# A change to a kernel

A Trainium2 kernel in raw Bass. Each change is traced through the code before it is run; then its result is given, and at the end why.

## The inputs

From the reference program:

~~~python
kernel_name = 'mk_seq_postln_d4_jaxref_r8_9bddb6'
~~~

The reference program's inputs, by name, type and shape:

~~~text
L0_attn_x: float32 [4, 512, 128]
L0_attn_W_attn: float32 [128, 384]
L0_attn_b_attn: float32 [384]
L0_attn_W_proj: float32 [128, 128]
L0_attn_b_proj: float32 [128]
L0_ffn_wqkv: float32 [2, 128, 1536]
L0_ffn_q_scale: float32 [2, 64]
L0_ffn_k_scale: float32 [2, 64]
L0_ffn_wo: float32 [2, 512, 128]
L0_ffn_ln_g: float32 [2, 128]
L0_ffn_ln_b: float32 [2, 128]
L0_ffn_w1: float32 [2, 128, 682]
L0_ffn_b1: float32 [2, 682]
L0_ffn_w2: float32 [2, 341, 128]
L0_ffn_b2: float32 [2, 128]
L1_attn_Wq: float32 [128, 128]
L1_attn_Wk: float32 [128, 128]
L1_attn_Wv: float32 [128, 128]
L1_attn_u: float32 [16, 8]
L1_attn_v: float32 [16, 8]
L1_attn_Wo: float32 [128, 128]
L1_attn_bo: float32 [128]
L1_ffn_Wg: float32 [8, 128]
L1_ffn_W1: float32 [8, 256, 128]
L1_ffn_W2: float32 [8, 256, 128]
L1_ffn_W3: float32 [8, 128, 256]
L2_attn_Wq: float32 [128, 128]
L2_attn_bq: float32 [128]
L2_attn_Wk: float32 [128, 128]
L2_attn_bk: float32 [128]
L2_attn_Wv: float32 [128, 128]
L2_attn_bv: float32 [128]
L2_attn_Wo: float32 [128, 128]
L2_attn_bo: float32 [128]
L2_ffn_w1_w: float32 [512, 128]
L2_ffn_w1_s: float32 [512]
L2_ffn_w2_w: float32 [512, 128]
L2_ffn_w2_s: float32 [512]
L2_ffn_h1_w: float32 [512, 512]
L2_ffn_h1_s: float32 [512]
L2_ffn_h2_w: float32 [512, 512]
L2_ffn_h2_s: float32 [512]
L2_ffn_w3_w: float32 [128, 512]
L2_ffn_w3_s: float32 [128]
L3_attn_Wq: float32 [1024, 128]
L3_attn_Wk: float32 [1024, 128]
L3_attn_Wv: float32 [1024, 128]
L3_attn_Wo: float32 [128, 1024]
L3_attn_bo: float32 [128]
L3_attn_rel_k_table: float32 [33, 64]
L3_attn_rel_v_table: float32 [33, 64]
L3_ffn_w_gate: float32 [16, 128]
L3_ffn_w1_e: float32 [16, 64, 128]
L3_ffn_w3_e: float32 [16, 64, 128]
L3_ffn_w2_e: float32 [16, 128, 64]
L3_ffn_w1_s: float32 [128, 128]
L3_ffn_w3_s: float32 [128, 128]
L3_ffn_w2_s: float32 [128, 128]
~~~

## The kernel

This version passes the check below. Parts that the changes do not touch are left out, as marked.

~~~python
import numpy as np
import concourse.bass as bass
from concourse import mybir
F32 = mybir.dt.float32
BF = mybir.dt.bfloat16
U32 = mybir.dt.uint32
ALU = mybir.AluOpType
ACT = mybir.ActivationFunctionType
AX = mybir.AxisListType.X
NB, NT, T = 4, 4, 512
NEG = -1e30
R8 = 1 / float(np.sqrt(np.float32(8.0)))
# ... lines 13 to 31 left out
    at, out = 0, {}
# ... lines 33 to 50 left out
    ca, sa = np.concatenate([cos, cos], 1), np.concatenate([-sin, sin], 1)
# ... lines 52 to 91 left out
    for n, sp in enumerate(parts(slopes)):
        al[2 * n], al[2 * n + 1] = sp[:, None], sp[:, None]
        ar[2 * n], ar[2 * n + 1] = 256 * (jj // 256), jj % 256
    for n, sp in enumerate(parts(-(slopes[:, None] * jj[None].astype(f)))):
# ... lines 96 to 126 left out
    wq, wk = v["L1_attn_Wq"], v["L1_attn_Wk"]
# ... lines 128 to 176 left out
        src = cb if r == "cb" else o
# ... lines 178 to 185 left out
        self.sem, self.name, self.per = sem, name, per
        self.begin = {k: base + per * i for i, k in enumerate(keys)}
    def at(self, key, part=None):
        if key not in self.begin:
# ... lines 190 to 194 left out
    def wait_ge(self, signal, *key, part=None):
        value = signal.at(key, part) if signal else 0
        if value and self.seen.get(signal.name, 0) < value:
            self.engine.wait_ge(signal.sem, value)
            self.seen[signal.name] = value
class Turns:
    def __init__(self, plan, n, freed_by):
        self.slot, self.before = {}, {}
        held, i = [(None,)] * n, 0
        for step in plan:
            if step[0] in freed_by:
                self.slot[step], self.before[step] = i % n, held[i % n]
                by = freed_by[step[0]]
                held[i % n] = (by, *step[1:]) if isinstance(by, Signal) else by(*step[1:])
                i += 1
    def freed(self, *step):
        return self.before[step]
class Core:
    def __init__(self, nc, A, out):
# ... lines 214 to 216 left out
        sb = lambda n, s, d=F32: self.enter(nc.sbuf_tensor(n, s, d))
# ... lines 218 to 221 left out
        self.XT = sb("XT", [128, NB, 516])
        self.XK = sb("XK", [128, NB, T])
        self.YB = sb("YB", [128, 2, T])
        self.ST = sb("ST", [128, 2, 64])
        self.words = 28100
        self.AR = sb("AR", [128, self.words])
        self.PS = self.enter(nc.psum_tensor("PS", [128, 8, 512], F32))
        self.bank = [self.PS[:, i, :] for i in range(8)]
        self.W = {}
# ... lines 231 to 278 left out
def normalise_vector(e, w, vs, ss, key, y, st, dst):
    for q in range(NT):
        i = e.bn_stats(st[:, 6 * q:6 * q + 6], y[:, 128 * q:128 * q + 128])
    i.then_inc(vs.sem, 1)
    at = vs.per - 5
    w.wait_ge(vs, *key, part=at + 1)
    for q in range(NT):
        i = e.bn_aggr(st[:, 24 + 2 * q:26 + 2 * q], st[:, 6 * q:6 * q + 6])
    i.then_inc(vs.sem, 1)
    w.wait_ge(vs, *key, part=at + 2)
    e.tensor_scalar_add(st[:, 32:36], st[:, 25:32:2], 1e-5).then_inc(vs.sem, 1)
    w.wait_ge(ss, *key)
    e.reciprocal(st[:, 40:44], st[:, 36:40]).then_inc(vs.sem, 1)
    w.wait_ge(vs, *key, part=at + 4)
    for q in range(NT):
        i = e.tensor_scalar(dst[:, 128 * q:128 * q + 128], y[:, 128 * q:128 * q + 128],
                            st[:, 24 + 2 * q:25 + 2 * q], st[:, 40 + q:41 + q], ALU.subtract, ALU.mult)
    i.then_inc(vs.sem, 1)
def normalise_scalar(e, w, vs, ss, key, st):
    w.wait_ge(vs, *key, part=vs.per - 2)
    e.activation(st[:, 36:40], st[:, 32:36], ACT.Sqrt).then_inc(ss.sem, 1)
# ... lines 300 to 305 left out
        self.C = C
        self.plan = [("pad",)] + [("turn", b) for b in range(NB)]
        self.parts = {"t": {"turn": 1}, "v": {"pad": 1, "turn": 1}}
        self.S = C.flags(self.plan, self.parts)
# ... lines 310 to 316 left out
        C, S = self.C, self.S
# ... lines 318 to 326 left out
        C, load = self.C, self.load
# ... lines 328 to 332 left out
class Paired:
    def __init__(self, C, kind):
        self.C, self.kind = C, kind
        nc, W = C.nc, C.W
        C.used = 0
# ... lines 338 to 341 left out
        self.PARTS = [bf(128, 768, 3) for _ in range(2)]
        self.FT, self.RST = [cv(128, 512) for _ in range(2)], [cv(128, 512) for _ in range(2)]
# ... lines 344 to 346 left out
        self.MB, self.MR = [bf(16, 192, 3) for _ in range(2)], cv(16, 128)
        self.OG = [[cv(128, 512) for _ in range(4)] for _ in range(2)]
        self.on, self.OT, self.RD = cv(128, 512), cv(128, 512), cv(128, 4, 16)
# ... lines 350 to 357 left out
        self.plan = self.order()
# ... lines 359 to 366 left out
        S = self.S = C.flags(self.plan, self.parts)
# ... lines 368 to 375 left out
        splits = [s for s in self.plan if s[0] in ("sa", "sb")]
        freed = {k: S[n] for k, n in (("sa", "v_sa"), ("sb", "g_sb"))}
        stored = lambda b, x: (S["y_store", x], b)
        self.ft, self.rst = Turns(splits, 2, freed), Turns(splits, 2, freed)
        self.pt = Turns(splits, 2, {"sa": stored, "sb": stored})
        self.slots = Turns(self.plan, 3, {"scores": S["v_scores"], "turned": S["s_turned"]})
        self.seven = Turns(self.plan, 1, {"lin": S["v_lin"], "rows": S["s_rows"], "value": S["v_value"], "piece": S["v_piece"],
                                          "proj": S["v_proj"], "turnx": S["s_turnx"]})
    def order(self):
        D, N = 12, 80
        plan, post = [("init",)], []
        def split(b, x):
            return [("lin", b, x), ("sb" if b else "sa", b, x)]
        plan += split(0, 1) + split(0, 0) + [("fetch", k) for k in range(4)]
        for t in range(N + D + 3):
            m = t - D
            b, at = t // 20, t % 20
# ... lines 393 to 423 left out
        for step in self.plan:
            if step[0] in self.parts["t"]:
                self.on_tensor(e, w, step)
    def on_tensor(self, e, w, step):
        C, S, W, M0 = self.C, self.S, self.C.W, self.M0
        kind, key = step[0], step[1:]
        b7, b6 = C.bank[7], C.bank[6]
        if kind in self.seven_kinds:
# ... lines 432 to 453 left out
            e.transpose(b7[0:16, 0:128], self.NM[k % 2].rearrange("p r a q -> p (r a q)"), C.ident).then_inc(S["t_rows"].sem, 1)
# ... lines 455 to 471 left out
        elif kind == "group":
# ... lines 473 to 479 left out
            for j in range(4):
                r, p = j // 2, j % 2
                at, a = ((5 * k + p, 0), (5 * k + 2 + p, 128), (5 * k + 4, 256 * p), (5 * k + 2 + p, 0))[kb]
# ... lines 483 to 501 left out
            i.then_inc(S["t_proj"].sem, 1)
# ... lines 503 to 505 left out
            i.then_inc(S["t_proj"].sem, 1)
# ... lines 507 to 510 left out
    seven_kinds = ("lin", "rows", "value", "piece", "proj", "turnx")
    def vector(self, e, w):
        for step in self.plan:
            if step[0] in self.parts["v"]:
                self.on_vector(e, w, step)
    def on_vector(self, e, w, step):
        C, S = self.C, self.S
        kind, key = step[0], step[1:]
        b7 = C.bank[7]
# ... lines 520 to 528 left out
        elif kind == "lin":
            b, x = key
            sp = ("sb" if b else "sa", b, x)
# ... lines 532 to 543 left out
            e.tensor_tensor(r, self.FT[self.ft.slot[step]], p[:, 0, :], ALU.subtract).then_inc(S["v_sa"].sem, 1)
            w.wait_ge(S["s_sa"], *key)
            e.tensor_tensor(p[:, 2, :], r, p[:, 1, :], ALU.subtract).then_inc(S["v_sa"].sem, 1)
        elif kind == "scores":
            k, f = key[0] // 5, key[0] % 5
            s = self.slots.slot[step]
            nm, src = self.NM[k % 2], C.PS[:, 2 * s:2 * s + 2, :]
# ... lines 551 to 560 left out
        elif kind == "value":
            b, = key
            dst, src = self.VP[b % 2].rearrange("p (k h) c -> p k h c", k=4), b7.rearrange("p (k h c) -> p k h c", k=4, h=16)
# ... lines 564 to 568 left out
            i.then_inc(S["v_value"].sem, 1)
        elif kind == "piece":
            b, q = key
            vp, rq = S["v_piece"], self.RD[:, q, :]
            o4 = b7.rearrange("p (h c) -> p h c", h=16)
# ... lines 574 to 584 left out
            e.tensor_tensor(y, y, b7, ALU.add).then_inc(S["v_proj"].sem, 1)
# ... lines 586 to 590 left out
        for step in self.plan:
# ... lines 592 to 594 left out
        C, S = self.C, self.S
        kind, key = step[0], step[1:]
        b7, b6 = C.bank[7], C.bank[6]
# ... lines 598 to 601 left out
            e.activation(p[:, 0, :], self.FT[self.ft.slot[step]], ACT.Copy).then_inc(S["s_sa"].sem, 1)
            w.wait_ge(S["v_sa"], *key, part=1)
            e.activation(p[:, 1, :], r, ACT.Copy).then_inc(S["s_sa"].sem, 1)
# ... lines 605 to 608 left out
            e.activation(self.MF[k % 2], b7[0:16, 0:128], ACT.Copy).then_inc(S["s_rows"].sem, 1)
# ... lines 610 to 626 left out
            e.activation(self.OT, b7, ACT.Copy).then_inc(S["s_proj"].sem, 1)
# ... lines 628 to 632 left out
            e.activation(C.XT[:, b, 0:512], b7, ACT.Copy).then_inc(S["s_turnx"].sem, 1)
    def gpsimd(self, e, w):
        for step in self.plan:
            if step[0] in self.parts["g"]:
                self.on_gpsimd(e, w, step)
    def on_gpsimd(self, e, w, step):
        C, S = self.C, self.S
        kind, key = step[0], step[1:]
# ... lines 641 to 643 left out
            i.then_inc(S["g_init"].sem, 1)
# ... lines 645 to 676 left out
        elif kind == "proj":
            b, = key
            w.wait_ge(S["v_fin"], b - 2)
            e.tensor_tensor(C.YB[:, b % 2, :].rearrange("p (q c) -> p q c", q=4), C.XK[:, b, :].rearrange("p (q c) -> p q c", q=4),
                            self.bo.unsqueeze(1).broadcast_to((128, 4, 128)), ALU.add).then_inc(S["g_proj"].sem, 1)
    def sync(self, e, w, weights):
        C, S = self.C, self.S
        for step in self.plan:
            kind, key = step[0], step[1:]
            if kind == "init" and self.kind == 2:
                w.wait_ge(S["g_init"])
                for _, KS in self.CK:
                    for r in range(2):
                        e.dma_start(KS[64 * r + 48:64 * r + 57], C.A["ar"].unsqueeze(1).broadcast_to((9, 2, 512))).then_inc(S["y_ar"].sem, 16)
            elif kind == "weights":
                weights(e, w)
            elif kind in ("sa", "sb"):
                b, x = key
                p, st = self.PARTS[self.pt.slot[step]], S["y_store", x]
# ... lines 696 to 698 left out
                w.wait_ge(S["v_sa" if kind == "sa" else "g_sb"], *key)
                if x:
                    e.dma_start(z[:, 0:3, :], p[:, 0:3, :]).then_inc(st.sem, 16)
                    e.dma_start(z[:, 3:5, :], p[:, 0:2, :]).then_inc(st.sem, 16)
                    e.dma_start(z[:, 5:6, :], p[:, 0:1, :]).then_inc(st.sem, 16)
                else:
                    for n, a, c in ((0, 0, 3), (1, 3, 2), (2, 5, 1)):
                        e.dma_start(z[:, a:a + c, :], p[:, n:n + 1, :].broadcast_to((128, c, 512))).then_inc(st.sem, 16)
            elif kind == "fetch":
# ... lines 708 to 710 left out
                w.wait_ge(S["g_init"])
                w.wait_ge(S["y_ar"])
                w.wait_ge(S["t_turned"], 5 * (k - 5) + 4)
                for x in (1, 0):
                    z = self.SP[b % 2][x].rearrange("(r i) -> r i", r=48)
                    w.wait_ge(S["y_store", x], b)
# ... lines 717 to 733 left out
class Shifted:
    FIRST = (((0, 3, 0),), ((0, 2, 0), (0, 0, 384)), ((0, 1, 0), (1, 2, 256)), ((1, 0, 0),), ((1, 1, 0), (1, 3, 384)))
    SECOND = (((0, 0, 0),), ((0, 1, 0), (1, 0, 384)), ((0, 2, 0), (1, 1, 256)), ((1, 3, 0),), ((1, 2, 0), (0, 3, 384)))
    def __init__(self, C):
        self.C = C
        W = C.W
        C.used = 0
# ... lines 741 to 750 left out
        self.PARTS = [cv(128, 768).bitcast(BF).rearrange("p (a i) -> p a i", a=3) for _ in range(2)]
        self.FT, self.RST, self.LO = [cv(128, 512) for _ in range(2)], [cv(128, 512) for _ in range(2)], cv(128, 512)
        self.vp = cv(128, 64, 32)
        self.PT = [cv(128, 2, 512) for _ in range(6)]
        self.MB = [cv(48, 64).bitcast(BF) for _ in range(2)]
        self.MP, self.MR = [cv(128, 24).bitcast(BF).rearrange("p (a r) -> p a r", a=3) for _ in range(2)], cv(128, 16)
        self.OG = [cv(128, 512) for _ in range(4)]
        self.on, self.OT = cv(128, 512), cv(128, 512)
        self.NMS, self.NMX = [cv(128, 4, 8) for _ in range(2)], [cv(128, 16, 4) for _ in range(2)]
        self.RD, self.QKV = cv(128, 4, 16), cv(128, 4, 128)
        self.TMP = cv(128, 512)
        self.SUP, self.VS = [cv(128, 4, 16) for _ in range(2)], [cv(128, 4, 128) for _ in range(2)]
        self.LASTROW = cv(128, 16)
        self.SP = [[[C.dram(f"SP{i}{gi}{x}", (6 * 128 * 512,), BF) for x in range(3)] for gi in range(2)] for i in range(2)]
        self.ZM = [C.dram(f"ZM{i}", (3 * 16 * 128,), BF) for i in range(2)]
# ... lines 766 to 776 stand in the diff
        for x in range(3):
            for gi in range(2):
                S["y_store", gi, x] = C.flag(f"y_store{3 * gi + x}", [(b,) for b in range(NB)], 48)
        for r in range(4):
            S["y_fetch", r] = C.flag(f"y_fetch{r}", [(k,) for k in range(r, 16, 4)], 48)
        for r in range(2):
# ... lines 783 to 811 stand in the diff
            if 0 <= m < N and m % 40 == 3:
                plan.append(("value", m // 40))
            if 0 <= m < N:
# ... lines 815 to 824 stand in the diff
                if g == 4:
# ... lines 826 to 847 stand in the diff
                self.on_tensor(e, w, step)
    def on_tensor(self, e, w, step):
# ... lines 850 to 879 stand in the diff
                for up, q, a in self.FIRST[f]:
                    lo, hi = (128 * q, 512) if up else (0, 128 * q + 128)
                    e.matmul(o[:, a:a + hi - lo], QS[0:96, up, j, 128 * q:128 * q + 128], KS[0:96, j, lo:hi], start=True, stop=False)
                    if up:
                        m = 128 if q == 3 else 256
                        i = e.matmul(o[:, a:a + m], W["idb"], self.upcor[:, 0:m], start=False, stop=True)
# ... lines 886 to 897 stand in the diff
            s = self.slots.slot[step]
            w.wait_ge(S["y_rows", k % 2], k)
            w.wait_ge(*self.slots.freed(*step))
            for r in range(2):
                j = 2 * pr + r
                for up, kb, a in self.SECOND[g]:
                    lo, hi = (0, 128 * kb + 128) if up else (128 * kb, 512)
# ... lines 905 to 907 left out
        elif kind == "group":
            k, g = key
            b = k // 4
            if g == 0:
                w.wait_ge(S["s_take"], k - 1)
                w.wait_ge(S["v_value"], b)
# ... lines 914 to 920 left out
        elif kind == "value":
            b, = key
            for k in range(4):
                i = e.matmul(b7[:, 128 * k:128 * k + 128], C.XT[:, b, 128 * k:128 * k + 128], self.wv, start=True, stop=True)
            i.then_inc(S["t_value"].sem, 1)
        elif kind == "piece":
            b, q = key
            w.wait_ge(S["s_take"], 4 * b + 3)
# ... lines 929 to 941 stand in the diff
        elif kind == "turnx":
            b, = key
            w.wait_ge(S["v_fin"], b)
            turn_tensor(e, C, b, b7).then_inc(S["t_turnx"].sem, 1)
    @property
    def upcor(self):
        at = offsets("cb")[0]
        return self.C.CB[:, at["up"][0]:at["cor"][1]]
    def vector(self, e, w):
        for step in self.plan:
            if step[0] in self.parts["v"]:
                self.on_vector(e, w, step)
    def on_vector(self, e, w, step):
        C, S, W = self.C, self.S, self.C.W
        kind, key = step[0], step[1:]
        b7 = C.bank[7]
        if kind == "init":
# ... lines 959 to 962 left out
            for _, KS in self.CK:
# ... lines 964 to 1004 stand in the diff
            k, f, pr = key[0] // 10, key[0] // 2 % 5, key[0] % 2
            s = self.slots.slot[step]
            nm, src = self.NMS[k % 2][:, 2 * pr:2 * pr + 2, :], C.PS[:, 2 * s:2 * s + 2, :]
            w.wait_ge(S["v_rows"], k - 2, part=1)
            w.wait_ge(S["t_scores"], *key)
            if f == 2:
                i = e.tensor_reduce(nm[:, :, 1:7:5], src.rearrange("p r (x j) -> p r x j", x=2), AX, ALU.max, negate=True)
            else:
                for up, q, a in self.FIRST[f]:
                    wd = 512 - 128 * q if up else 128 * q + 128
                    i = e.tensor_reduce(nm[:, :, 4 * up + q:4 * up + q + 1], src[:, :, a:a + wd], AX, ALU.max, negate=True)
            i.then_inc(S["v_scores"].sem, 1)
        elif kind == "rows":
            k, = key
            b, c = k // 4, k % 4
            vr, nm = S["v_rows"], self.NMS[k % 2]
# ... lines 1021 to 1027 stand in the diff
            e.scalar_tensor_tensor(o, sup, -1.0, o, ALU.mult, ALU.min).then_inc(vr.sem, 1)
        elif kind == "value":
# ... lines 1030 to 1033 left out
            e.tensor_copy(self.vp.rearrange("p (k h) c -> p k h c", k=4)[:, :, :, 0:8],
                          b7.rearrange("p (k h c) -> p k h c", k=4, h=16)).then_inc(S["v_value"].sem, 1)
        elif kind == "first":
            b, = key
            sup = self.SUP[b % 2]
            w.wait_ge(S["v_rows"], 4 * b + 3)
            e.tensor_tensor(sup, sup, self.NMX[b % 2].rearrange("p h q -> p q h"), ALU.add).then_inc(S["v_first"].sem, 1)
        elif kind == "piece":
            self.piece_vector(e, w, *key)
        elif kind == "proj":
            b, = key
            y = C.YB[:, b % 2, :]
# ... lines 1046 to 1055 stand in the diff
            w.wait_ge(S["v_lk"], b, gi)
        elif x == 1:
# ... lines 1058 to 1087 stand in the diff
        o4 = b7.rearrange("p (h c) -> p h c", h=16)
        src, dn = o4[:, :, 0:8], o4[:, :, 8]
        dst = self.on[:, 128 * q:128 * q + 128].rearrange("p (h c) -> p h c", h=16)
        rq = self.RD[:, q, :]
        w.wait_ge(S["t_piece"], b, q)
# ... lines 1093 to 1106 stand in the diff
            if step[0] in self.parts["s"]:
                self.on_scalar(e, w, step)
    def on_scalar(self, e, w, step):
        C, S = self.C, self.S
# ... lines 1111 to 1128 stand in the diff
            w.wait_ge(S["t_group"], (m - 6) // 10, (m - 6) // 2 % 5)
            w.wait_ge(S["t_turned"], m)
            e.activation(self.PT[m % 6], C.PS[:, 2 * s:2 * s + 2, :], ACT.Exp).then_inc(S["s_turned"].sem, 1)
        elif kind == "take":
# ... lines 1133 to 1135 left out
            e.activation(self.OG[k % 4], b6, ACT.Copy).then_inc(S["s_take"].sem, 1)
        elif kind == "first":
# ... lines 1138 to 1150 stand in the diff
            e.activation(C.XT[:, b, 0:512], b7, ACT.Copy).then_inc(S["s_turnx"].sem, 1)
    def gpsimd(self, e, w):
        for step in self.plan:
            if step[0] in self.parts["g"]:
                self.on_gpsimd(e, w, step)
    def on_gpsimd(self, e, w, step):
        C, S = self.C, self.S
        kind, key = step[0], step[1:]
        if kind == "init":
            e.memset(self.LASTROW, 0.0).then_inc(S["g_init"].sem, 1)
            w.wait_ge(S["g_init"], part=1)
            e.affine_select(out=self.LASTROW, in_=self.LASTROW, compare_op=ALU.not_equal, fill=NEG,
# ... lines 1163 to 1179 stand in the diff
            e.tensor_copy(p[:, 1, :], r).then_inc(gs.sem, 1)
            w.wait_ge(gs, *key, part=3)
            e.tensor_tensor(p[:, 2, :], r, p[:, 1, :], ALU.subtract).then_inc(gs.sem, 1)
        elif kind == "rows":
            k, = key
            b, c = k // 4, k % 4
# ... lines 1186 to 1192 stand in the diff
            w.wait_ge(gr, k, part=2)
            e.tensor_copy(mp[:, 1, :], self.MR).then_inc(gr.sem, 1)
            w.wait_ge(gr, k, part=3)
            e.tensor_tensor(mp[:, 2, :], self.MR, mp[:, 1, :], ALU.subtract).then_inc(gr.sem, 1)
        elif kind == "turned":
# ... lines 1198 to 1209 left out
        elif kind == "proj":
            b, = key
            w.wait_ge(S["v_fin"], b - 2)
            e.tensor_tensor(C.YB[:, b % 2, :].rearrange("p (q c) -> p q c", q=4), C.XK[:, b, :].rearrange("p (q c) -> p q c", q=4),
                            self.bo.unsqueeze(1).broadcast_to((128, 4, 128)), ALU.add).then_inc(S["g_proj"].sem, 1)
    def sync(self, e, w, weights):
        S = self.S
        for step in self.plan:
# ... lines 1218 to 1231 stand in the diff
                    e.dma_start(z[:, 5:6, :], p[:, 0:1, :]).then_inc(st.sem, 16)
                else:
                    for n, a, c in ((0, 0, 3), (1, 3, 2), (2, 5, 1)):
                        e.dma_start(z[:, a:a + c, :], p[:, n:n + 1, :].broadcast_to((128, c, 512))).then_inc(st.sem, 16)
            elif kind == "fetch":
                k, = key
                b, gi, c0 = k // 4, k // 2 % 2, k % 2
                QS, KS = self.CK[k % 4]
                w.wait_ge(S["t_turned"], 10 * (k - 4) + 9)
                for x in range(3):
                    src = self.SP[b % 2][gi][x].rearrange("(r i) -> r i", r=96)[:, 2048 * c0:2048 * c0 + 2048]
# ... lines 1243 to 1253 stand in the diff
                    e.dma_start(QS[96:99, x, :, :].rearrange("p h i -> p (h i)"), z.rearrange("(a i) -> a i", a=3)).then_inc(S["y_rows", k % 2].sem, 16)
class Local:
    def __init__(self, C):
        self.C = C
        C.used = 0
# ... lines 1259 to 1269 left out
        self.O, self.OT = [rc(4160 + 512 * i, 512) for i in range(2)], [rc(5184, 512), cv(128, 512)]
        self.plan = self.order()
# ... lines 1272 to 1280 left out
        S = self.S = C.flags(self.plan, self.parts)
# ... lines 1282 to 1287 left out
    def order(self):
        N, plan, work = 32, [("init",), ("tabs",)], []
# ... lines 1290 to 1303 left out
        for n in range(N + 2):
# ... lines 1305 to 1334 left out
            if n >= 2 and n % 4 == 1:
                L, at = n // 4 - 1, 2 * n
# ... lines 1337 to 1349 left out
        for at, L, steps in work:
# ... lines 1351 to 1359 left out
        for step in self.plan:
            if step[0] in self.parts["t"]:
                self.on_tensor(e, w, step)
    def on_tensor(self, e, w, step):
        C, S, W = self.C, self.S, self.C.W
        kind, key = step[0], step[1:]
# ... lines 1366 to 1368 left out
        if step in self.ring.slot:
            o = C.bank[2 + self.ring.slot[step]]
            w.wait_ge(*self.ring.freed(*step))
        if kind in ("proj", "v"):
# ... lines 1373 to 1375 left out
                     start=True, stop=True).then_inc(S["t_" + kind].sem, 1)
        elif kind in ("turnq", "turnk"):
# ... lines 1378 to 1381 left out
            i.then_inc(S["t_" + kind].sem, 1)
# ... lines 1383 to 1402 left out
            i.then_inc(S["t_flip"].sem, 1)
        elif kind == "av":
            PT = self.PT[n % 2]
# ... lines 1406 to 1419 left out
            i.then_inc(S["t_ot"].sem, 1)
# ... lines 1421 to 1426 left out
        elif kind in ("mid", "five"):
            L = n
# ... lines 1429 to 1434 left out
            i.then_inc(S["t_" + kind].sem, 1)
        elif kind in ("one", "two"):
            L = n
            w.wait_ge(S["s_mid" if kind == "one" else "v_ln"], L)
            for q in range(NT):
                src = self.HT[:, L % NB, 64 + 128 * q:192 + 128 * q] if kind == "one" else self.GLS[:, 0, 128 * q:128 * q + 128]
                i = e.transpose(o[:, 128 * q:128 * q + 128], src, C.ident)
            i.then_inc(S["t_" + kind].sem, 1)
        elif kind in ("hg", "ha"):
# ... lines 1444 to 1447 left out
        elif kind == "four":
            L = n
# ... lines 1450 to 1459 left out
        for step in self.plan:
            if step[0] in self.parts["v"]:
                self.on_vector(e, w, step)
    def on_vector(self, e, w, step):
        C, S, W, X1 = self.C, self.S, self.C.W, self.X1
# ... lines 1465 to 1494 left out
        elif kind == "norm":
            L = n
# ... lines 1497 to 1535 left out
        elif kind == "two":
            L = n
# ... lines 1538 to 1547 left out
        elif kind == "four":
            L = n
# ... lines 1550 to 1632 left out
    def on_gpsimd(self, e, w, step):
# ... lines 1634 to 1638 left out
        elif kind == "tabs":
            for l in (0, 1):
                for i, (a, x) in enumerate((("rqa", "qs"), ("rqb", "qss"), ("rka", "ks"), ("rkb", "kss"))):
                    last = e.tensor_tensor(self.TB[l][i], W[a].rearrange("p (t d) -> p t d", t=4),
# ... lines 1643 to 1657 left out
    def sync(self, e, w, weights):
        S = self.S
        for step in self.plan:
            if step[0] == "even":
# ... lines 1662 to 1665 left out
                src = self.VO[(n - 1) % 4] if n % 4 else self.VO[n % 4]
# ... lines 1667 to 1682 left out
class Experts:
# ... lines 1684 to 1701 left out
    def order(self):
        gate = lambda b: [("gate1", b), ("gate2", b), ("gate3", b)]
        plan, todo = gate(0), []
        for n in range(self.N + 2):
            if n < self.N:
                plan.append(("hidden", n))
                if n % 16 == 3 and n // 16 + 1 < NB:
                    todo = gate(n // 16 + 1)
# ... lines 1710 to 1754 left out
    def vector(self, e, w):
        C, S, W = self.C, self.S, self.C.W
        for step in self.plan:
# ... lines 1758 to 1796 left out
            elif kind == "outward":
# ... lines 1798 to 1800 left out
                src = y if ex else C.XK[:, b, :]
# ... lines 1802 to 2665 left out
~~~

## The check

Each version is built for the chip and then run in the instruction-level simulator with its race detector on. The run must end, and the outputs must be finite and agree with the reference within bounds. A version can fail by a data race, a semaphore race, a deadlock, NaN or inf, wrong values, a read of memory that it has not written, or a refusal by the build. The simulator fills memory that was never written with NaN and refuses most reads of bytes that still belong to an earlier tile. The race detector takes semaphore waits and drains, with what follows from them, as order. Queue order serves between TensorE's matmuls and transposes, except in the row-tile case below; on another engine it does not order a compute instruction's write after an earlier compute instruction's read, whatever the distance. It also counts as data races, when nothing orders them, two engines on one PSUM bank and 32-partition quadrant, reads included; two matmuls from different row tiles of one tiling mode into one bank and quadrant; and two Pool instructions in which different Q7 cores both read or both write the same 16 partitions, the cores being counted from each operand's start partition. A wait on an engine's compute instruction covers its earlier compute instructions. Most reads of SBUF or PSUM bytes last written under another tensor's name are refused, padding included.

## Change 1, to the kernel above

~~~diff
--- before.py
+++ after.py
@@ -766,11 +766,11 @@
         self.wv, self.wo, self.bo = W["Wv1"], W["Wo1"], W["bo1"]
         self.plan = self.order()
         self.parts = {
-            "t": {"lk": 1, "ls": 1, "lw": 1, "beside": 3, "scores": 1, "rows": 1, "turned": 1, "group": 1, "value": 1, "piece": 1,
-                  "proj": 2, "turnx": 1},
-            "v": {"init": 3, "lk": 1, "ls": 1, "lw": 1, "lu": 1, "sa": 2, "beside": 7, "scores": 1, "rows": 2, "value": 1, "first": 1,
-                  "piece": 4, "proj": 1, "fin": 5},
-            "s": {"sa": 2, "rows": 1, "turned": 1, "take": 1, "first": 1, "proj": 1, "fin": 1, "turnx": 1},
+            "t": {"lk": 1, "ls": 1, "lw": 1, "beside": 1, "scores": 1, "flip": 1, "turned": 1, "group": 1, "value": 1, "piece": 1,
+                  "ot": 1, "proj": 1, "turnx": 1},
+            "v": {"init": 3, "lk": 1, "ls": 1, "lw": 1, "lu": 1, "sa": 1, "beside": 4, "scores": 1, "rows": 2, "value": 1, "first": 1,
+                  "piece": 4, "proj": 1, "ln": 3, "fin": 2},
+            "s": {"sa": 1, "flip": 1, "turned": 1, "take": 1, "first": 1, "ot": 1, "ln": 1, "turnx": 1},
             "g": {"init": 2, "lw": 1, "sb": 4, "rows": 4, "turned": 1, "proj": 1},
         }
         S = self.S = C.flags(self.plan, self.parts)
@@ -783,29 +783,27 @@
             S["y_rows", r] = C.flag(f"y_back{r}", [(k,) for k in range(r, 16, 2)], 32)
         S["y_out"] = C.flag("y_out", [(k,) for k in range(16)], 16)
         stored = lambda b, gi, x: (S["y_store", gi, x], b)
-        splits = [s for s in self.plan if s[0] in ("sa", "sb")]
-        freed = {k: S[n] for k, n in (("sa", "v_sa"), ("sb", "g_sb"))}
-        self.ft = Turns([s for s in splits if s[3] != 1], 2, freed)
-        self.rst = Turns(splits, 2, freed)
-        self.pt = Turns(splits, 2, {"sa": stored, "sb": stored})
+        splits = [("split", *s[1:4]) for s in self.plan if s[0] == "sb" or s[0] == "sa" and s[4] == 0]
+        self.ft = Turns([s for s in splits if s[3] != 1], 2, {"split": self.done})
+        self.rst = Turns(splits, 2, {"split": self.done})
+        self.pt = Turns(splits, 2, {"split": stored})
         self.slots = Turns(self.plan, 3, {"scores": S["v_scores"], "turned": S["s_turned"]})
-        self.seven = Turns(self.plan, 1, {"lk": S["v_lk"], "ls": S["v_ls"], "lw": S["v_lw"], "beside": S["v_beside"], "rows": S["s_rows"],
-                                          "value": S["v_value"], "piece": S["v_piece"], "proj": S["v_proj"], "turnx": S["s_turnx"]})
+        ahead = {"lk": S["v_lk"], "ls": S["v_ls"], "lw": S["v_lw"]}
+        first = [s for s in self.plan if s[0] in ahead and s[1:3] == (0, 0)]
+        self.early = Turns(first, 6, ahead)
+        self.seven = Turns([s for s in self.plan if s not in first], 1, {
+            **ahead, "beside": S["v_beside"], "flip": S["s_flip"], "value": S["v_value"], "piece": S["v_piece"], "ot": S["s_ot"],
+            "proj": S["v_proj"], "turnx": S["s_turnx"]})
     def order(self):
-        D, N = 18, 160
-        plan, post, todo = [("init",)], [], []
-        def ahead(b):
-            out, sp = [], "sb" if b else "sa"
-            for gi in range(2):
-                out += [[("lk", b, gi), (sp, b, gi, 0)], [("ls", b, gi, 0)], [("lw", b, gi, 0), (sp, b, gi, 1)],
-                        [("ls", b, gi, 1)], [("lw", b, gi, 1), ("lu", b, gi), (sp, b, gi, 2)]]
-            return out
-        begin = ahead(0)
-        for i, x in enumerate(begin):
-            plan += x
-            if i % 5 == 4:
-                plan += [("fetch", 2 * (i // 5)), ("fetch", 2 * (i // 5) + 1)]
-        plan.append(("beside", 0))
+        D, N = 20, 160
+        post, todo = [], []
+        sa = lambda x, p: ("sa", 0, 0, x, p)
+        plan = [("init",), ("lk", 0, 0), ("ls", 0, 0, 0), sa(0, 0), ("lw", 0, 0, 0), sa(0, 1), ("ls", 0, 0, 1), sa(1, 0),
+                ("lw", 0, 0, 1), sa(1, 1), ("lu", 0, 0), sa(2, 0), sa(2, 1), ("fetch", 0), ("fetch", 1)]
+        def ahead(b, gi):
+            return [[("lk", b, gi), ("sb", b, gi, 0)], [("ls", b, gi, 0)], [("lw", b, gi, 0), ("sb", b, gi, 1)],
+                    [("ls", b, gi, 1)], [("lw", b, gi, 1)], [("lu", b, gi), ("sb", b, gi, 2)]]
+        beside = lambda b: [[("beside", b, x)] for x in range(3)]
         for t in range(N + D + 5):
             m = t - D
             b, at = t // 40, t % 40
@@ -815,10 +813,12 @@
                 plan.append(("turned", m))
             if t < N:
                 plan.append(("scores", t))
-            if t == 8:
+            if t == 20:
                 plan.append(("weights",))
-            if at == 0:
-                todo = ahead(b + 1) if b + 1 < NB else []
+            if t == 0:
+                todo = ahead(0, 1) + [[("fetch", 2), ("fetch", 3)]] + beside(0)
+            if at == 2 and b + 1 < NB:
+                todo += ahead(b + 1, 0) + ahead(b + 1, 1) + beside(b + 1)
             if m >= 4 and m % 2 == 0 and m < N + 4:
                 k, g = (m - 4) // 10, (m - 4) // 2 % 5
                 plan.append(("group", k, g))
@@ -826,22 +826,23 @@
                     plan.append(("take", k))
                     if k % 4 == 3:
                         post += [[("first", k // 4)]] + [[("piece", k // 4, q)] for q in range(NT)]
-                        post += [[(s, k // 4)] for s in ("proj", "fin", "turnx")]
+                        post += [[(s, k // 4)] for s in ("ot", "proj", "ln", "fin", "turnx")]
             if 10 <= t < N + 10 and t % 10 == 2:
                 plan.append(("rows", t // 10 - 1))
-            if t % 2 == 1:
-                if todo:
+            if 10 <= t < N + 10 and t % 10 == 6:
+                plan.append(("flip", t // 10 - 1))
+            elif t % 10 in (0, 1, 3, 5, 7, 8, 9) or t < 11:
+                if post:
+                    plan += post.pop(0)
+                elif todo:
                     plan += todo.pop(0)
-                elif post:
-                    plan += post.pop(0)
-                if at == 39 and b + 1 < NB:
-                    plan.append(("beside", b + 1))
             if 0 <= m < N and m % 10 == 9 and m // 10 + 4 < 16:
                 plan.append(("fetch", m // 10 + 4))
         for x in post:
             plan += x
         return plan
-    seven_kinds = ("lk", "ls", "lw", "beside", "rows", "value", "piece", "proj", "turnx")
+    def linear(self, *step):
+        return self.C.bank[self.early.slot[step] if step in self.early.slot else 7]
     def tensor(self, e, w):
         for step in self.plan:
             if step[0] in self.parts["t"]:
@@ -850,30 +851,30 @@
         C, S, W = self.C, self.S, self.C.W
         kind, key = step[0], step[1:]
         b7, b6 = C.bank[7], C.bank[6]
-        if kind in self.seven_kinds:
+        if step in self.seven.before:
             w.wait_ge(*self.seven.freed(*step))
         if kind == "lk":
             b, gi = key
-            e.matmul(b7, W["WkX"][:, 128 * gi:128 * gi + 128], C.XT[:, b, 0:512], start=True, stop=True).then_inc(S["t_lk"].sem, 1)
+            e.matmul(self.linear(*step), W["WkX"][:, 128 * gi:128 * gi + 128], C.XT[:, b, 0:512], start=True,
+                     stop=True).then_inc(S["t_lk"].sem, 1)
         elif kind in ("ls", "lw"):
             b, gi, up = key
             wq = W["WqX" if kind == "ls" else "WqS"][:, 128 * gi:128 * gi + 128]
-            e.matmul(b7, wq, C.XT[:, b, up:512 + up], start=True, stop=True).then_inc(S["t_" + kind].sem, 1)
+            e.matmul(self.linear(*step), wq, C.XT[:, b, up:512 + up], start=True, stop=True).then_inc(S["t_" + kind].sem, 1)
         elif kind == "beside":
-            b, = key
+            b, part = key
             qn = W["WqX"].rearrange("p (g c) -> p g c", g=2)[:, :, 0:64]
             kn = W["WkX"].rearrange("p (g c) -> p g c", g=2)[:, :, 0:64]
-            for part, (o, x) in enumerate(((0, qn), (1, kn), (1, self.wv))):
-                if part:
-                    w.wait_ge(S["v_beside"], b, part=(1, 2)[part - 1])
-                for k in range(4):
-                    i = e.matmul(b7[:, 128 * k:128 * k + 128], C.XT[:, b, 128 * k + o:128 * k + 128 + o], x, start=True, stop=True)
-                i.then_inc(S["t_beside"].sem, 1)
+            o, x = ((0, qn), (1, kn), (1, self.wv))[part]
+            for k in range(4):
+                i = e.matmul(b7[:, 128 * k:128 * k + 128], C.XT[:, b, 128 * k + o:128 * k + 128 + o], x, start=True, stop=True)
+            i.then_inc(S["t_beside"].sem, 1)
         elif kind == "scores":
             k, f, pr = key[0] // 10, key[0] // 2 % 5, key[0] % 2
             QS, KS = self.CK[k % 4]
             s = self.slots.slot[step]
             w.wait_ge(S["y_fetch", k % 4], k)
+            w.wait_ge(S["v_lw"], 0, 0, 1)
             w.wait_ge(*self.slots.freed(*step))
             for r in range(2):
                 o, j = C.bank[2 * s + r], 2 * pr + r
@@ -886,12 +887,11 @@
                     else:
                         i = e.matmul(o[:, a + hi - 128:a + hi], W["idb"], W["cau"], start=False, stop=True)
             i.then_inc(S["t_scores"].sem, 1)
-        elif kind == "rows":
+        elif kind == "flip":
             k, = key
-            b, c = k // 4, k % 4
             w.wait_ge(S["g_rows"], k)
             e.matmul(b7[0:48, 0:128], self.MP[k % 2].rearrange("p a r -> p (a r)"), W["idb"], start=True,
-                     stop=True).then_inc(S["t_rows"].sem, 1)
+                     stop=True).then_inc(S["t_flip"].sem, 1)
         elif kind == "turned":
             k, g, pr = key[0] // 10, key[0] // 2 % 5, key[0] % 2
             QS, KS = self.CK[k % 4]
@@ -929,13 +929,15 @@
             for c in range(4):
                 i = e.transpose(b7[:, 128 * c:128 * c + 128], self.OG[c][:, 128 * q:128 * q + 128], C.ident)
             i.then_inc(S["t_piece"].sem, 1)
-        elif kind == "proj":
+        elif kind == "ot":
             b, = key
             w.wait_ge(S["v_piece"], b, 3)
             for q in range(NT):
                 i = e.transpose(b7[:, 128 * q:128 * q + 128], self.on[:, 128 * q:128 * q + 128], C.ident)
-            i.then_inc(S["t_proj"].sem, 1)
-            w.wait_ge(S["s_proj"], b)
+            i.then_inc(S["t_ot"].sem, 1)
+        elif kind == "proj":
+            b, = key
+            w.wait_ge(S["s_ot"], b)
             for q in range(NT):
                 i = e.matmul(b7[:, 128 * q:128 * q + 128], self.OT[:, 128 * q:128 * q + 128], self.wo, start=True, stop=True)
             i.then_inc(S["t_proj"].sem, 1)
@@ -964,41 +966,41 @@
                 i = e.memset(KS[96:99, :, :], 1.0)
             i.then_inc(vi.sem, 1)
         elif kind == "lk":
-            b, gi = key
-            sp = ("sb" if b else "sa", b, gi, 0)
+            sp = ("split", *key, 0)
             w.wait_ge(*self.ft.freed(*sp))
-            w.wait_ge(S["t_lk"], b, gi)
-            e.tensor_tensor(self.FT[self.ft.slot[sp]], b7, W["Tk"], ALU.add).then_inc(S["v_lk"].sem, 1)
+            w.wait_ge(S["t_lk"], *key)
+            e.tensor_tensor(self.FT[self.ft.slot[sp]], self.linear(*step), W["Tk"], ALU.add).then_inc(S["v_lk"].sem, 1)
         elif kind == "ls":
             b, gi, up = key
-            sp = ("sb" if b else "sa", b, gi, 2)
+            sp = ("split", b, gi, 2)
             f = self.FT[self.ft.slot[sp]] if up else self.LO
             if up:
                 w.wait_ge(*self.ft.freed(*sp))
-            elif gi or b:
-                pb, pg = (b, gi - 1) if gi else (b - 1, 1)
-                w.wait_ge(S["g_sb" if pb else "v_sa"], pb, pg, 1)
+            elif b + gi:
+                pb, pg = (b, 0) if gi else (b - 1, 1)
+                w.wait_ge(*self.done(pb, pg, 1))
                 w.wait_ge(S["v_lu"], pb, pg)
             w.wait_ge(S["t_ls"], *key)
-            e.scalar_tensor_tensor(f, b7, W["uvX"][:, gi:gi + 1], W["Cu" if up else "Cl"], ALU.add, ALU.mult).then_inc(S["v_ls"].sem, 1)
+            e.scalar_tensor_tensor(f, self.linear(*step), W["uvX"][:, gi:gi + 1], W["Cu" if up else "Cl"], ALU.add,
+                                   ALU.mult).then_inc(S["v_ls"].sem, 1)
         elif kind == "lw":
             b, gi, up = key
             w.wait_ge(S["g_lw"], *((b, gi, 0) if up else (b, 0, 1) if gi else (b - 1, 1, 1)))
             w.wait_ge(S["t_lw"], *key)
-            e.scalar_tensor_tensor(self.TMP, b7, W["uvS"][:, gi:gi + 1], W["Su" if up else "Sl"], ALU.add, ALU.mult).then_inc(S["v_lw"].sem, 1)
+            e.scalar_tensor_tensor(self.TMP, self.linear(*step), W["uvS"][:, gi:gi + 1], W["Su" if up else "Sl"], ALU.add,
+                                   ALU.mult).then_inc(S["v_lw"].sem, 1)
         elif kind == "lu":
-            b, gi = key
-            f = self.FT[self.ft.slot["sb" if b else "sa", b, gi, 2]]
-            w.wait_ge(S["g_lw"], b, gi, 1)
+            f = self.FT[self.ft.slot[("split", *key, 2)]]
+            w.wait_ge(S["g_lw"], *key, 1)
             e.scalar_tensor_tensor(f, self.LO, W["acm"], f, ALU.mult, ALU.add).then_inc(S["v_lu"].sem, 1)
         elif kind == "sa":
-            p, r = self.PARTS[self.pt.slot[step]], self.RST[self.rst.slot[step]]
-            src = self.LO if step[3] == 1 else self.FT[self.ft.slot[step]]
-            w.wait_ge(S["s_sa"], *key, part=1)
-            w.wait_ge(*self.rst.freed(*step))
-            e.tensor_tensor(r, src, p[:, 0, :], ALU.subtract).then_inc(S["v_sa"].sem, 1)
+            src, p, r = self.buffers(*key[0:3])
             w.wait_ge(S["s_sa"], *key)
-            e.tensor_tensor(p[:, 2, :], r, p[:, 1, :], ALU.subtract).then_inc(S["v_sa"].sem, 1)
+            if key[3]:
+                e.tensor_tensor(p[:, 2, :], r, p[:, 1, :], ALU.subtract).then_inc(S["v_sa"].sem, 1)
+            else:
+                w.wait_ge(*self.rst.freed("split", *key[0:3]))
+                e.tensor_tensor(r, src, p[:, 0, :], ALU.subtract).then_inc(S["v_sa"].sem, 1)
         elif kind == "beside":
             self.beside_vector(e, w, *key)
         elif kind == "scores":
@@ -1021,7 +1023,7 @@
             o = self.NMX[b % 2][:, 4 * c:4 * c + 4, :]
             sup = self.SUP[b % 2][:, :, 4 * c:4 * c + 4].rearrange("p q h -> p h q")
             w.wait_ge(S["v_scores"], 10 * k + 9)
-            w.wait_ge(S["v_beside"], b)
+            w.wait_ge(S["v_beside"], b, 1)
             w.wait_ge(S["v_first"], b - 2)
             e.tensor_tensor(o, nm[:, :, 0:4], nm[:, :, 4:8], ALU.min).then_inc(vr.sem, 1)
             w.wait_ge(vr, k, part=1)
@@ -1046,10 +1048,29 @@
             w.wait_ge(S["g_proj"], b)
             w.wait_ge(S["t_proj"], b)
             e.tensor_tensor(y, y, b7, ALU.add).then_inc(S["v_proj"].sem, 1)
+        elif kind == "ln":
+            b, = key
+            vl, y, st = S["v_ln"], C.YB[:, b % 2, :], C.ST[:, b % 2, :]
+            w.wait_ge(S["v_proj"], b)
+            for q in range(NT):
+                i = e.bn_stats(st[:, 6 * q:6 * q + 6], y[:, 128 * q:128 * q + 128])
+            i.then_inc(vl.sem, 1)
+            w.wait_ge(vl, b, part=1)
+            for q in range(NT):
+                i = e.bn_aggr(st[:, 24 + 2 * q:26 + 2 * q], st[:, 6 * q:6 * q + 6])
+            i.then_inc(vl.sem, 1)
+            w.wait_ge(vl, b, part=2)
+            e.tensor_scalar_add(st[:, 32:36], st[:, 25:32:2], 1e-5).then_inc(vl.sem, 1)
         elif kind == "fin":
             b, = key
-            w.wait_ge(S["v_proj"], b)
-            normalise_vector(e, w, S["v_fin"], S["s_fin"], key, C.YB[:, b % 2, :], C.ST[:, b % 2, :], C.XK[:, b, :])
+            y, st, dst = C.YB[:, b % 2, :], C.ST[:, b % 2, :], C.XK[:, b, :]
+            w.wait_ge(S["s_ln"], b)
+            e.reciprocal(st[:, 40:44], st[:, 36:40]).then_inc(S["v_fin"].sem, 1)
+            w.wait_ge(S["v_fin"], b, part=1)
+            for q in range(NT):
+                i = e.tensor_scalar(dst[:, 128 * q:128 * q + 128], y[:, 128 * q:128 * q + 128],
+                                    st[:, 24 + 2 * q:25 + 2 * q], st[:, 40 + q:41 + q], ALU.subtract, ALU.mult)
+            i.then_inc(S["v_fin"].sem, 1)
     def formed(self, w, b, gi, x):
         S = self.S
         if x == 0:
@@ -1058,30 +1079,36 @@
             w.wait_ge(S["g_lw"], b, gi, 0)
         else:
             w.wait_ge(S["v_lu"], b, gi)
-    def beside_vector(self, e, w, b):
+    def done(self, b, gi, x):
+        return (self.S["g_sb"], b, gi, x) if b + gi else (self.S["v_sa"], 0, 0, x, 1)
+    def buffers(self, *split):
+        s = ("split", *split)
+        src = self.LO if split[2] == 1 else self.FT[self.ft.slot[s]]
+        return src, self.PARTS[self.pt.slot[s]], self.RST[self.rst.slot[s]]
+    def beside_vector(self, e, w, b, part):
         C, S, W = self.C, self.S, self.C.W
-        b7, vb, QKV = C.bank[7], self.S["v_beside"], self.QKV
-        sup = self.SUP[b % 2]
-        w.wait_ge(S["t_beside"], b, part=1)
-        for k in range(4):
-            i = e.tensor_tensor(QKV[:, k, 0:128], b7[:, 128 * k:128 * k + 128], W["ub"], ALU.add)
-        i.then_inc(vb.sem, 1)
-        w.wait_ge(S["t_beside"], b, part=2)
-        w.wait_ge(vb, b, part=1)
-        e.tensor_tensor(QKV[:, :, 0:128], QKV[:, :, 0:128], b7.rearrange("p (k c) -> p k c", k=4), ALU.mult).then_inc(vb.sem, 1)
-        w.wait_ge(vb, b, part=2)
-        w.wait_ge(S["v_piece"], b - 2, 3)
-        for k in range(4):
-            i = e.tensor_reduce(sup[:, k, :].rearrange("p (g h) -> p g h", g=2),
-                                QKV[:, k, :].rearrange("p (g c h) -> p g h c", g=2, c=8), AX, ALU.add)
-        i.then_inc(vb.sem, 1)
-        w.wait_ge(vb, b, part=3)
-        e.tensor_scalar(sup, sup, R8, None, ALU.mult).then_inc(vb.sem, 1)
-        w.wait_ge(vb, b, part=4)
-        w.wait_ge(S["g_init"], part=2)
-        e.tensor_tensor(sup[:, 3, :], sup[:, 3, :], self.LASTROW, ALU.add).then_inc(vb.sem, 1)
-        w.wait_ge(S["t_beside"], b, part=3)
-        e.tensor_copy(self.VS[b % 2], b7.rearrange("p (k c) -> p k c", k=4)).then_inc(vb.sem, 2)
+        vb, QKV, sup = self.S["v_beside"], self.QKV, self.SUP[b % 2]
+        o4 = C.bank[7].rearrange("p (k c) -> p k c", k=4)
+        w.wait_ge(S["t_beside"], b, part)
+        if part == 0:
+            e.tensor_tensor(QKV, o4, W["ub"].unsqueeze(1).broadcast_to((128, 4, 128)), ALU.add).then_inc(vb.sem, 4)
+        elif part == 1:
+            w.wait_ge(vb, b, 0)
+            e.tensor_tensor(QKV, QKV, o4, ALU.mult).then_inc(vb.sem, 1)
+            w.wait_ge(vb, b, 1, part=1)
+            w.wait_ge(S["v_piece"], b - 2, 3)
+            for k in range(4):
+                i = e.tensor_reduce(sup[:, k, :].rearrange("p (g h) -> p g h", g=2),
+                                    QKV[:, k, :].rearrange("p (g c h) -> p g h c", g=2, c=8), AX, ALU.add)
+            i.then_inc(vb.sem, 1)
+            w.wait_ge(vb, b, 1, part=2)
+            e.tensor_scalar(sup, sup, R8, None, ALU.mult).then_inc(vb.sem, 1)
+            w.wait_ge(vb, b, 1, part=3)
+            w.wait_ge(S["g_init"], part=2)
+            e.tensor_tensor(sup[:, 3, :], sup[:, 3, :], self.LASTROW, ALU.add).then_inc(vb.sem, 1)
+        else:
+            w.wait_ge(S["v_piece"], b - 2, 3)
+            e.tensor_copy(self.VS[b % 2], o4).then_inc(vb.sem, 4)
     def piece_vector(self, e, w, b, q):
         C, S = self.C, self.S
         b7, vp = C.bank[7], S["v_piece"]
@@ -1093,14 +1120,14 @@
         sup = self.SUP[b % 2]
         vs = self.VS[b % 2][:, q, :].rearrange("p (h c) -> p h c", h=16)
         w.wait_ge(S["s_first"], b)
-        w.wait_ge(S["v_beside"], b)
+        w.wait_ge(S["v_beside"], b, 2)
         e.tensor_tensor(rq, dn, sup[:, q, :], ALU.add)
         e.tensor_tensor(vs, vs, sup[:, q, :].unsqueeze(2).broadcast_to((128, 16, 8)), ALU.mult).then_inc(vp.sem, 1)
         w.wait_ge(vp, b, q, part=1)
         e.tensor_tensor(vs, src, vs, ALU.add).then_inc(vp.sem, 1)
         e.reciprocal(rq, rq).then_inc(vp.sem, 1)
         w.wait_ge(vp, b, q, part=3)
-        w.wait_ge(S["t_proj"], b - 1, part=1)
+        w.wait_ge(S["t_ot"], b - 1)
         e.tensor_tensor(dst, vs, rq.unsqueeze(2).broadcast_to((128, 16, 8)), ALU.mult).then_inc(vp.sem, 1)
     def scalar(self, e, w):
         for step in self.plan:
@@ -1111,18 +1138,19 @@
         kind, key = step[0], step[1:]
         b7, b6 = C.bank[7], C.bank[6]
         if kind == "sa":
-            p, r = self.PARTS[self.pt.slot[step]], self.RST[self.rst.slot[step]]
-            src = self.LO if step[3] == 1 else self.FT[self.ft.slot[step]]
-            self.formed(w, *key)
-            w.wait_ge(*self.pt.freed(*step))
-            e.activation(p[:, 0, :], src, ACT.Copy).then_inc(S["s_sa"].sem, 1)
-            w.wait_ge(S["v_sa"], *key, part=1)
-            e.activation(p[:, 1, :], r, ACT.Copy).then_inc(S["s_sa"].sem, 1)
-        elif kind == "rows":
+            src, p, r = self.buffers(*key[0:3])
+            if key[3]:
+                w.wait_ge(S["v_sa"], *key[0:3], 0)
+                e.activation(p[:, 1, :], r, ACT.Copy).then_inc(S["s_sa"].sem, 1)
+            else:
+                self.formed(w, *key[0:3])
+                w.wait_ge(*self.pt.freed("split", *key[0:3]))
+                e.activation(p[:, 0, :], src, ACT.Copy).then_inc(S["s_sa"].sem, 1)
+        elif kind == "flip":
             k, = key
             w.wait_ge(S["y_out"], k - 2)
-            w.wait_ge(S["t_rows"], k)
-            e.activation(self.MB[k % 2], b7[0:48, 0:128], ACT.Copy).then_inc(S["s_rows"].sem, 1)
+            w.wait_ge(S["t_flip"], k)
+            e.activation(self.MB[k % 2], b7[0:48, 0:128], ACT.Copy).then_inc(S["s_flip"].sem, 1)
         elif kind == "turned":
             m, = key
             s = self.slots.slot[step]
@@ -1138,13 +1166,16 @@
             b, = key
             w.wait_ge(S["v_first"], b)
             e.activation(self.SUP[b % 2], self.SUP[b % 2], ACT.Exp).then_inc(S["s_first"].sem, 1)
-        elif kind == "proj":
+        elif kind == "ot":
             b, = key
             w.wait_ge(S["t_proj"], b - 1)
-            w.wait_ge(S["t_proj"], b, part=1)
-            e.activation(self.OT, b7, ACT.Copy).then_inc(S["s_proj"].sem, 1)
-        elif kind == "fin":
-            normalise_scalar(e, w, S["v_fin"], S["s_fin"], key, C.ST[:, key[0] % 2, :])
+            w.wait_ge(S["t_ot"], b)
+            e.activation(self.OT, b7, ACT.Copy).then_inc(S["s_ot"].sem, 1)
+        elif kind == "ln":
+            b, = key
+            st = C.ST[:, b % 2, :]
+            w.wait_ge(S["v_ln"], b)
+            e.activation(st[:, 36:40], st[:, 32:36], ACT.Sqrt).then_inc(S["s_ln"].sem, 1)
         elif kind == "turnx":
             b, = key
             w.wait_ge(S["t_turnx"], b)
@@ -1163,17 +1194,16 @@
                             base=-127, pattern=[[0, 16]], channel_multiplier=1).then_inc(S["g_init"].sem, 1)
         elif kind == "lw":
             b, gi, up = key
-            f = self.FT[self.ft.slot["sb" if b else "sa", b, gi, 2]] if up else self.LO
+            f = self.FT[self.ft.slot["split", b, gi, 2]] if up else self.LO
             w.wait_ge(S["v_lw"], *key)
             e.tensor_tensor(f, f, self.TMP, ALU.add).then_inc(S["g_lw"].sem, 1)
         elif kind == "sb":
             gs = S["g_sb"]
-            src = self.LO if step[3] == 1 else self.FT[self.ft.slot[step]]
-            p, r = self.PARTS[self.pt.slot[step]], self.RST[self.rst.slot[step]]
+            src, p, r = self.buffers(*key)
             self.formed(w, *key)
-            w.wait_ge(*self.pt.freed(*step))
+            w.wait_ge(*self.pt.freed("split", *key))
             e.tensor_copy(p[:, 0, :], src).then_inc(gs.sem, 1)
-            w.wait_ge(*self.rst.freed(*step))
+            w.wait_ge(*self.rst.freed("split", *key))
             w.wait_ge(gs, *key, part=1)
             e.tensor_tensor(r, src, p[:, 0, :], ALU.subtract).then_inc(gs.sem, 1)
             w.wait_ge(gs, *key, part=2)
@@ -1186,7 +1216,7 @@
             gr, mp = S["g_rows"], self.MP[k % 2]
             f = self.NMX[b % 2][:, 4 * c:4 * c + 4, :].rearrange("p h q -> p (h q)")
             w.wait_ge(S["v_rows"], k)
-            w.wait_ge(S["t_rows"], k - 2)
+            w.wait_ge(S["t_flip"], k - 2)
             e.tensor_copy(mp[:, 0, :], f).then_inc(gr.sem, 1)
             w.wait_ge(gr, k, part=1)
             e.tensor_tensor(self.MR, f, mp[:, 0, :], ALU.subtract).then_inc(gr.sem, 1)
@@ -1218,14 +1248,14 @@
             kind, key = step[0], step[1:]
             if kind == "weights":
                 weights(e, w)
-            elif kind in ("sa", "sb"):
-                b, gi, x = key
-                p, st = self.PARTS[self.pt.slot[step]], S["y_store", gi, x]
+            elif kind == "sb" or kind == "sa" and key[3]:
+                b, gi, x = key[0:3]
+                p, st = self.buffers(b, gi, x)[1], S["y_store", gi, x]
                 z = self.SP[b % 2][gi][x].rearrange("(a p i) -> p a i", a=6, p=128)
                 for c in range(2):
                     k = 4 * (b - 2) + 2 * gi + c
                     w.wait_ge(S["y_fetch", k % 4], k)
-                w.wait_ge(S["v_sa" if kind == "sa" else "g_sb"], *key)
+                w.wait_ge(*self.done(b, gi, x))
                 if x:
                     e.dma_start(z[:, 0:3, :], p[:, 0:3, :]).then_inc(st.sem, 16)
                     e.dma_start(z[:, 3:5, :], p[:, 0:2, :]).then_inc(st.sem, 16)
@@ -1243,11 +1273,11 @@
                     dst = QS[0:96, x - 1, :, :] if x else KS[0:96]
                     w.wait_ge(S["y_store", gi, x], b)
                     e.dma_start(dst.rearrange("p h i -> p (h i)"), src).then_inc(S["y_fetch", k % 4].sem, 16)
-            elif kind == "rows":
+            elif kind == "flip":
                 k, = key
                 QS, z, mb = self.CK[k % 4][0], self.ZM[k % 2], self.MB[k % 2]
                 w.wait_ge(S["y_rows", k % 2], k - 2)
-                w.wait_ge(S["s_rows"], k)
+                w.wait_ge(S["s_flip"], k)
                 e.dma_start(z.rearrange("(p i) -> p i", p=48), mb).then_inc(S["y_out"].sem, 16)
                 w.wait_ge(S["y_out"], k)
                 for x in range(2):
~~~

### Trace

1. The hunks, in the diff's order.
 - Parts tables: `beside` is keyed (b, part), with 1 (t) and 4 (v) counts each. `flip`, `ot` and `ln` become steps, and `sa` is keyed with a fifth field.
 - Turns: `ft`, `rst`, `pt` run over ("split", b, gi, x). `early` gives PSUM banks to the first linears, and `seven` covers bank 7 for the rest.
 - `order`: D goes from 18 to 20. `todo` is refilled at `at == 2`, `post` is popped before `todo`, and `beside` moves into `todo`.
 - Tensor: `linear` chooses the bank, `scores` waits on `v_lw`, `beside` is split, and `ot` is separated from `proj`.
 - Vector: `lk/ls/lw/lu/sa` use the new names, `ln` and `fin` are separated, and `beside_vector` is split over QKV, SUP and VS.
 - Scalar, gpsimd and sync: `sa` halves, `flip`, `ot`, `ln`, and waits through `done` and `buffers`.

2. Early banks. `first` holds lk(0,0), ls(0,0,0), lw(0,0,0), ls(0,0,1), lw(0,0,1), so slots 0 to 4 and banks 0 to 4, one use each. Can `scores` 0 write banks 0 and 1 while VectorE still reads one? The line `w.wait_ge(S["v_lw"], 0, 0, 1)` stands ahead of the score matmuls. That is VectorE's last read of these banks, and a wait on it covers the earlier ones. No bank conflict there.

3. Splits of (0,0). FT takes slot 0 for x=0 and slot 1 for x=2. RST takes 0, 1, 0 and PARTS 0, 1, 0. ScalarE at sa(0,0) writes p0. VectorE waits `s_sa` and writes r. ScalarE at sa(0,1) waits `v_sa(0,0,0,0)` and writes p1. VectorE waits `s_sa(0,0,0,1)` and writes p2. Does x=2 overwrite PARTS[0] before it is stored? Its `pt.freed` is `y_store[0,0]` for b=0, incremented by SyncE at ("sa",0,0,0,1), which is earlier in the plan and waits `done(0,0,0)`. RST[0] is freed by the same `done`. Closed.

4. LO. ls(0,1,0) rewrites it. Its last readers are ScalarE and VectorE at x=1 and `lu`. The waits `self.done(pb, pg, 1)` and `v_lu(pb, pg)` cover all three. TMP is guarded by the `g_lw` wait, as (0,0,0) for up=1 and (0,0,1) for (0,1,0).

5. `ot` and `proj`. The `on` tile is rewritten only after `t_ot(b-1)`, OT only after `t_proj(b-1)`, and PE's `proj` waits `s_ot(b)`. Bank 7 passes through `s_ot`, then `v_proj`. `fin` waits `s_ln(b)`, which follows `v_ln(b)`. These hold.

6. First trips of `order`. At t=0 `todo` holds 6 items of ahead(0,1), the fetches of 2 and 3, and 3 beside items. Since t<11 pops every trip, the linears leave at t=0 to 5, the fetches at t=6, and beside(0,0..2) at t=7, 8, 9. scores for k=2 begin at t=20, after fetch 2. The t=2 refill adds 6+6+3 = 15 items for b=1. They leave at t = 10, 11, 13, 15, 17, 18, 19, 20, 21, 23, 25, 27, 28, 29, 30. For b=1 the `v_piece` key is (-1, 3), which names no step of the plan, as in the passing form for b below 2. That trip goes through, and `todo` is empty after t=30.

7. Middle trip, b+1 = 2. The refill comes at t=42 (at=2, b=1): ahead(2,0) gives 6 items, ahead(2,1) gives 6, and beside(2,0), (2,1), (2,2) are items 13, 14, 15. t=42 has residue 2 and pops nothing. The pops are t = 43, 45, 47, 48, 49 (items 1 to 5), 50, 51, 53, 55, 57, 58, 59 (items 6 to 12), 60 (item 13) and 61 (item 14), provided that `post` is empty.

8. Is `post` empty until then? Block 0's entries come with take(3), at k=3, g=4. (m-4)//2 = 19 gives m=42, and with D=20 that is t=62. So nothing is in `post` at t=60 or t=61. ("beside", 2, 1) enters the plan at t=61. From t=62 `post` holds first(0), piece(0,0..3), ot, proj, ln, fin, turnx. Its pops are t=63 for first, then 65, 67, 68, 69 for the four pieces, so piece(0,3) is placed at t=69.

9. What does VectorE do at ("beside", 2, 1)? It waits `t_beside(2, 1)`, which PE can supply: bank 7 was freed by `v_beside(2, 0)`, incremented by 4 at once. It waits `vb(2, 0)`, multiplies into QKV, waits part 1, then reaches `w.wait_ge(S["v_piece"], b - 2, 3)`, that is `v_piece(0, 3)`. This is a real key with a positive value, since ("piece", 0, 3) stands in the plan. Its increments are VectorE's own, issued in `piece_vector`, eight plan trips later in the same in-order stream.

10. Could another engine raise that semaphore, or could `seen` skip the wait? In this stage `vp = S["v_piece"]` is incremented only in `piece_vector` on VectorE. No piece of this stage has been issued yet, so of this stage's counts `seen` holds nothing for that name. VectorE's stream is walked in plan order, so it stops here on its own later instruction.

11. Does the old ordering explain why this wait passed before? There D=18 put take(3) at t=60. The ten items for b=2 went at odd t from 41 to 59, and the eight post items at 61 to 75. beside(2) was appended at t=79, after piece(0,3). The new queue moves beside(2,1) ahead of the pieces, while the wait remains.

12. Remaining places. `flip(k)` at residue 6 follows `rows` at residue 2, and MP is guarded by `t_flip(k-2)`. The `ub` broadcast read on VectorE is a zero-step free dimension, and QKV is 128 by 4 by 128, fully written. beside(2,2) is popped after the post items, so its own `v_piece` wait would have been fine. The bodies of `flags` and of `at` are partly left out; the keys and parts used agree with the tables.

13. Weighing. Steps 2 to 5 show no race in the early part, and none of the new names is read before it is written. Steps 7 to 10 give a wait that VectorE can never satisfy, fixed by plan order on every schedule and met in block 2's preparation. Once VectorE halts, PE, ScalarE and the rest stall behind it. The forecast is a deadlock.

Verdict before the run: it deadlocks (chance of passing: 3 in 100).

### Result

The version deadlocked.

~~~text
DeadlockException: Deadlock detected!
simulate(): machine quiescent with 54 timeline(s) still parked — deadlock:
  core 0 I-15344: parked on SemWait { wait: SyncWait { sync_type: semaphore, id: 126, ant_name: Some("v_piece"), wait_mode: sem_ge_imm, wait_value: Some(48), wait_reg: None }, receive_overhead_ns: 7 }
  core 0 I-20407: parked on SemWait { wait: SyncWait { sync_type: semaphore, id: 115, ant_name: Some("t_turned"), wait_mode: sem_ge_imm, wait_value: Some(124), wait_reg: None }, receive_overhead_ns: 8 }
[cut]
~~~

## Trying a fix

Step 9 found it: VectorE parks at ("beside", 2, 1) on `v_piece(0, 3)`. The 48 is 16 above a base of likely 32. ScalarE's `t_turned` 124 fits m=43 over Paired's likely 80: PE sticks ahead of it, at `value` 1, which needs `v_beside`. ("beside", 3, 1) at t=101 repeats the slip.

~~~diff
--- before.py
+++ after.py
@@ -819,5 +819,7 @@
                 todo = ahead(0, 1) + [[("fetch", 2), ("fetch", 3)]] + beside(0)
             if at == 2 and b + 1 < NB:
-                todo += ahead(b + 1, 0) + ahead(b + 1, 1) + beside(b + 1)
+                todo += ahead(b + 1, 0) + ahead(b + 1, 1)
+            if at == 22 and b + 1 < NB:
+                todo += beside(b + 1)
             if m >= 4 and m % 2 == 0 and m < N + 4:
                 k, g = (m - 4) // 10, (m - 4) // 2 % 5
~~~

`post` is filled in trips 62 and 102, which pop nothing, and is popped before `todo`. So `beside` 2 leaves at t=78 to 80 and `beside` 3 at t=118 to 120, after the pieces of blocks 0 and 1 and before `rows` 8 (t=92) and 12 (t=132). `beside` 1 keeps its place. Step counts stay equal. The risk is a race in later blocks that the early stop hid; the printed waits show none. Chance of passing: 88 in 100.

The patched version passed the check.

The pass confirms that no engine is left waiting on its own later step and that the checked run shows no race; the patched version was not run on a chip. It cures the fault. The bases 32 and 80 in the cause are guesses at left-out lines, which the run does not test. Given up is early placement: `("beside", 2, 0)` moves from t=60 to 78 and `("beside", 3, 0)` from 100 to 118, though part 0 waits on no piece.

## Why change 1 failed

The rule comes from the code: each engine walks `self.plan` in order, so a wait in a step can be met only by increments that its own engine issued earlier or that another engine has made or can still reach. Before the change, `if at == 39 and b + 1 < NB:` queued `beside` outside `todo`, behind the pieces. The Trainium skill's TensorE page ("TensorE: Matmul & The Clock Gate") gives VectorE a strict FIFO queue, so a chip would be expected to hang too (not run).

The trace in hindsight. The forecast was right. Steps 7 to 10 decided it, and their trips recount correctly. The failing result alone settles neither the base of `v_piece` nor which stalled engine holds the `t_turned` wait. The pass of the patched version, which changes only when `beside` is queued, bears out the plan order as the fault. Step 10's "`seen` holds nothing for that name" holds only for this stage's counts, since `Paired` waits on `v_piece` too, in lines that are left out. Step 12 rests on `flags`, also partly left out. Step 11's account of the old order recounts correctly.

To carry over. When a change moves steps between queues of an in-order plan, compute the trip of each moved step, of each step whose increments it awaits and of each step that awaits it (here, among others, `rows`), in every block where the wait's key is real (here, for `v_piece`, blocks 2 and 3). A wait by an engine on its own later step is a deadlock.
